# A change to a kernel

A Trainium2 kernel in raw Bass. Each change is traced through the code before it is run; then its result is given, and at the end why.

## The inputs

The reference program's inputs, by name, type and shape:

~~~text
x: float32 [4, 256, 256]
ctx_512: float32 [4, 256, 64]
mask_SxS2_bk1: bool [256, 256]
mask_BxS2_bf0: bool [4, 256]
L0_xattn_Wq: float32 [64, 64]
L0_xattn_bq: float32 [64]
L0_xattn_Wk: float32 [64, 64]
L0_xattn_bk: float32 [64]
L0_ffn_classifier_w: float32 [12, 256]
L0_ffn_e_score_correction_bias: float32 [12]
L0_ffn_gate_w: float32 [8, 128, 256]
L0_ffn_up_w: float32 [8, 128, 256]
L0_ffn_down_w: float32 [8, 256, 128]
L1_ffn_gate_w: float32 [256, 8]
L1_ffn_up_w: float32 [256, 1024]
L1_ffn_down_w: float32 [1024, 256]
L1_ffn_expert_weight: float32 [256, 256]
L1_ffn_ln_gamma: float32 [256]
L1_ffn_ln_beta: float32 [256]
L2_xattn_q_norm_w: float32 [256]
L2_xattn_k_norm_w: float32 [64]
L2_xattn_w_out: float32 [256, 256]
L2_ffn_Wgate: float32 [32, 256]
L2_ffn_Wg: float32 [32, 256, 128]
L2_ffn_Wu: float32 [32, 256, 128]
L2_ffn_Wd: float32 [32, 128, 256]
L3_ffn_gate_w: float32 [8, 256]
L3_ffn_expert_w: float32 [8, 256, 256]
L3_ffn_expert_b: float32 [8, 256]
~~~

## The kernel

This version passes the check below. Parts that the changes do not touch are left out, as marked.

~~~python
from contextlib import ExitStack
import numpy as np
import concourse.bass as bass
from concourse import mybir
F32 = mybir.dt.float32
F32R = mybir.dt.float32r
BF16 = mybir.dt.bfloat16
I32 = mybir.dt.int32
U8 = mybir.dt.uint8
U32 = mybir.dt.uint32
ALU = mybir.AluOpType
ACT = mybir.ActivationFunctionType
AX_X = mybir.AxisListType.X
P = 128
B, S, H = 4, 256, 256
TOK = B * S
TILES = TOK // P
HALF = TOK // 2
CTX = 64
EPS = 1e-5
ROOT_GUESS = float(0x5F3759DF)
MASKED = -3.0e38
TURN_BANKS = {"a": ((0, 2), (6, 7)), "f": ((0, 1), (2, 3)), "o": ((0, 1), (2, 3))}
SPREAD_BANK = 2
PROJECT_BANKS = (0, 1, 6, 7)
MAX_BANK = 0
ST_BANK = 2
OT_BANK, SUM_BANK = 6, 7
G_BANK, U_BANK, LOGIT_BANK = 4, 5, 7
ROUTED = (12, 8, 32, 8)
ROUTER_AT = (0, 12, 20, 52)
SENTINEL = -3.0e38
TAKEN = 3.0e38
class Chain:
    def __init__(self, eng, sem):
        self.eng, self.sem, self.n = eng, sem, 0
    def mark(self, ins):
        ins.then_inc(self.sem, 1)
        self.n += 1
    def join(self):
        self.eng.wait_ge(self.sem, self.n)
    def step(self, ins):
        self.mark(ins)
        self.join()
def product3(pe, out, parts, start, stop):
    ins = None
    for n, (Lh, Ll, Rh, Rl) in enumerate(parts):
        first, last = n == 0, n == len(parts) - 1
        pe.matmul(out, Lh, Rh, start=start and first, stop=False, skip_group_check=True)
        pe.matmul(out, Lh, Rl, start=False, stop=False, skip_group_check=True)
        ins = pe.matmul(out, Ll, Rh, start=False, stop=stop and last, skip_group_check=True)
    return ins
TURNS = ("f0", "a1", "f1", "a2", "o2", "f2", "a3", "f3")
def z_at(tag, n):
    return TILES * TURNS.index(tag) + n
def bank_at(tag, n):
    return 4 * TURNS.index(tag) + n
class Head:
    def __init__(self, D, causal, before, peer=None):
        self.D, self.causal = D, causal
        self.HJ = P // D
        self.KJ = self.HJ // 4
        self.R = 4 * D + 2
        self.scale = D ** -0.5
        self.steps = 2 * B
        self.units = self.steps * self.KJ
        self.chunks = 3 if causal else 4
        self.bufs = 4 if causal else 3
        self.tile = "c" if causal else "g"
        self.first = peer.first + peer.steps if peer else 0
        self.step0 = before.step0 + before.steps if before else 0
        self.unit0 = before.unit0 + before.units if before else 0
        self.chunk0 = before.chunk0 + before.units * before.chunks if before else 0
    def buf(self, n):
        return (self.first + n) % self.bufs
    def uses(self, n):
        return (self.first + n) // self.bufs + 1
    def q_sem(self, n):
        return f"a_{self.tile}q{self.buf(n)}"
    def k_sem(self, n):
        return f"a_{self.tile}k{self.buf(n)}"
    def m_sem(self, n):
        return f"a_{self.tile}m{self.buf(n)}"
def build(nc, a, out):
    ctx = ExitStack()
    with ctx:
        def sb(name, shape, dt=F32):
            return ctx.enter_context(nc.sbuf_tensor(name, list(shape), dt))
        sems = {}
        def sem(name):
            if name not in sems:
                sems[name] = ctx.enter_context(nc.semaphore(name))
            return sems[name]
        ps = ctx.enter_context(nc.psum_tensor("ps", [P, 8, 512], F32))
# ... lines 95 to 149 left out
        def pair_of(flat, at, rows=P, n=512):
            return flat[0:rows, at:at + 2 * n].rearrange("p (a b) -> p a b", a=2)
# ... lines 152 to 172 left out
        kst8 = nc.dram_tensor("kst8", [32, 8, TOK], F32).ap()
        kst16 = nc.dram_tensor("kst16", [64, 4, TOK], F32).ap()
        wsc = {L: nc.dram_tensor(f"wsc{L}", [ROUTED[L], TOK], F32).ap() for L in (0, 2)}
        def routers(L, j, parts=2):
            return router_s[:, j, 0:parts, ROUTER_AT[L]:ROUTER_AT[L] + ROUTED[L]]
# ... lines 178 to 180 left out
        NEXP = {0: 8, 1: 8, 2: 32}
        WCOLS = {0: 768, 1: 512, 2: 768}
        def units(hd):
            return range(hd.units + hd.KJ + 4)
        def stages(hd, s):
            return s, s - hd.KJ - 2, s - hd.KJ - 3, s - hd.KJ - 4
# ... lines 187 to 196 left out
        def b3(pair):
            return brow[:, pair // 2, (pair % 2) * 512:(pair % 2 + 1) * 512]
# ... lines 199 to 233 left out
            def experts(L):
                pk = a[f"experts{L}"]
                def raw_load(pair, eb):
                    sp.dma_start(raw[:, eb, 0:WCOLS[L]], pk[2 * pair + eb, :, :]).then_inc(sem(f"f{L}_raw{eb}"), 16)
                def row_load(pair, eb):
                    sp.dma_start(spread[:, eb, :].bitcast(F32), wsc[L][2 * pair + eb, :].partition_broadcast(P)
                                 ).then_inc(sem(f"f{L}_row{eb}"), 16)
                gated = L != 1
                if L == 0:
                    sp.wait_ge(sem("pads"), 1)
                if L > 0:
                    sp.wait_ge(sem(f"f{L-1}_split0"), NEXP[L - 1] // 2)
                    sp.wait_ge(sem(f"f{L-1}_split1"), NEXP[L - 1] // 2)
                raw_load(0, 0)
                raw_load(0, 1)
                if gated:
                    sp.wait_ge(sem(f"f{L}_wT"), 1)
                    sp.dma_start(wsc[L][:, :], wT[0:ROUTED[L], :]).then_inc(sem(f"f{L}_wsc"), 16)
                    sp.wait_ge(sem(f"f{L}_wsc"), 16)
                    row_load(0, 1)
                with sp.Fori(1, NEXP[L] // 2) as pair:
                    for eb in (0, 1):
                        sp.wait_ge(sem(f"f{L}_split{eb}"), pair)
                        raw_load(pair, eb)
                        if gated:
                            sp.wait_ge(sem(f"f{L}_hm"), pair * 4 + (2 * eb - 2))
                            row_load(pair, eb)
            def attention(L):
                hd = grouped[L]
                sp.wait_ge(sem("lo_ready"), bank_at(f"a{L}", 2))
                def step_load(n):
                    b, j = divmod(n, 2)
                    if n == 4:
                        sp.wait_ge(sem("lo_ready"), bank_at(f"a{L}", 4))
                    if n >= hd.bufs:
                        sp.wait_ge(sem("a_st1"), hd.unit0 + (n - hd.bufs + 1) * hd.KJ)
                    cols = slice(b * S, b * S + S)
                    for part, src in enumerate((zh, zl, zh, zl)):
                        sp.dma_start(stacked(hd, n, part * hd.D, (part + 1) * hd.D).bitcast(F32),
                                     src[:, j, cols].bitcast(F32)).then_inc(sem(hd.q_sem(n)), 16)
                for n in range(3):
                    step_load(n)
                for n in range(hd.steps):
                    sp.wait_ge(sem("a_mlo"), hd.step0 + n + 1)
                    for part in (0, 1):
                        row = 4 * hd.D + part
                        sp.dma_start(stacked(hd, n, row, row + 1).bitcast(F32),
                                     mT[0:2 * hd.HJ, n % 2, part, :].bitcast(F32)).then_inc(sem(hd.m_sem(n)), 16)
                    if 1 <= n < hd.steps - 2:
                        step_load(n + 2)
# ... lines 284 to 399 left out
            def experts(L):
                cols = WCOLS[L]
                n_pair = NEXP[L] // 2
                if L == 1:
                    pool.wait_ge(sem("k16_stored"), 64)
                if L > 0:
                    pool.wait_ge(sem(f"f{L-1}_down"), 2 * NEXP[L - 1])
                def split(pair, eb, peeled):
                    pool.wait_ge(sem(f"f{L}_raw{eb}"), 16 * (pair + 1))
                    if not peeled:
                        pool.wait_ge(sem(f"f{L}_down"), pair * 4 + (2 * eb - 2))
                    pool.tensor_tensor(wh[:, eb, 0:cols], raw[:, eb, 0:cols], one[:, :].broadcast_to([P, cols]),
                                       ALU.mult).then_inc(sem(f"f{L}_hi{eb}"), 1)
                    pool.wait_ge(sem(f"f{L}_hi{eb}"), pair + 1)
                    pool.tensor_tensor(wl[:, eb, 0:cols], raw[:, eb, 0:cols], wh[:, eb, 0:cols].bitcast(F32),
                                       ALU.subtract).then_inc(sem(f"f{L}_split{eb}"), 1)
                split(0, 0, True)
                split(0, 1, True)
                if L == 0:
                    tables()
                if L == 1:
                    rotation_tables()
                with pool.Fori(1, n_pair) as pair:
                    split(pair, 0, False)
                    split(pair, 1, False)
            def attention(L):
                hd, ks = grouped[L], (ks16 if grouped[L].causal else ks8)
                kst = kst16 if hd.causal else kst8
                pool.wait_ge(sem("lo_ready"), bank_at(f"a{L}", 2))
                if L == 1:
                    pool.wait_ge(sem("k8_stored"), 64)
                if L == 2:
                    pool.wait_ge(sem("k16_stored"), 64)
                def load(n):
                    b, j = divmod(n, 2)
                    if n >= hd.bufs:
                        pool.wait_ge(sem("a_st1"), hd.unit0 + (n - hd.bufs + 1) * hd.KJ)
                    pool.dma_start(ks[0:4 * hd.D, hd.buf(n), :].rearrange("r (k t) -> r k t", t=S).bitcast(F32),
                                   kst[:, j * hd.KJ:(j + 1) * hd.KJ, b * S:b * S + S]).then_inc(sem(hd.k_sem(n)), 16)
                    pool.dma_start(stacked(hd, n, 4 * hd.D, 4 * hd.D + 2).rearrange("r (h s) -> r h s", s=S).bitcast(F32),
                                   zeros[:, :, :].broadcast_to([2, hd.HJ, S])).then_inc(sem(hd.k_sem(n)), 16)
                def finish(n):
                    b, j = divmod(n, 2)
                    pool.wait_ge(sem("a_recip"), hd.step0 + n + 1)
                    v = att[:, n % 2, :, 0:hd.HJ * (hd.D + 1)].rearrange("p t (h d) -> p t h d", d=hd.D + 1)
                    r = attr[:, n % 2, :, 0:hd.HJ].rearrange("p t (h o) -> p t h o", o=1
                                                             ).broadcast_to([P, 2, hd.HJ, hd.D])
                    at = (slice(None), slice(2 * b, 2 * b + 2), slice(j * P, (j + 1) * P))
                    o = z[at] if hd.causal else attn[:, :, :]
                    pool.tensor_tensor(o.rearrange("p t (h d) -> p t h d", d=hd.D), v[:, :, :, 0:hd.D], r, ALU.mult
                                       ).then_inc(sem("z_ready" if hd.causal else "a_divided"), 1)
                    if not hd.causal:
                        done = n + 1 + (hd.steps if L == 3 else 0)
                        pool.wait_ge(sem("a_divided"), done)
                        pool.tensor_tensor(x[at], x[at], attn[:, :, :], ALU.add).then_inc(sem("a_done"), 1)
                        pool.wait_ge(sem("a_done"), done)
                for n in range(hd.bufs):
                    load(n)
                if L == 1:
                    keys()
                for n in range(hd.bufs, hd.steps):
                    load(n)
                    finish(n - hd.bufs)
                for n in range(hd.steps - hd.bufs, hd.steps):
                    finish(n)
            def queries():
                cut = "p (h d) -> p h d"
                for t in range(TILES):
                    pool.wait_ge(sem("a2_qn"), t + 1)
                    c.mark(pool.tensor_tensor(qsin[:, t, :].rearrange(cut, d=16)[:, :, 0:8],
                                       qn[:, t, :].rearrange(cut, d=16)[:, :, 8:16],
                                       rotation[:, 1, t % 2, :].rearrange(cut, d=16)[:, :, 0:8], ALU.mult))
                    pool.tensor_tensor(qsin[:, t, :].rearrange(cut, d=16)[:, :, 8:16],
                                       qn[:, t, :].rearrange(cut, d=16)[:, :, 0:8],
                                       rotation[:, 1, t % 2, :].rearrange(cut, d=16)[:, :, 8:16], ALU.mult
                                       ).then_inc(sem("a2_qs"), 1)
            experts(0)
            attention(1)
            experts(1)
            queries()
            attention(2)
            experts(2)
            attention(3)
            pool.wait_ge(sem("f2_down"), 2 * NEXP[2])
            for pair in range(4):
                eb = pair % 2
                pool.wait_ge(sem(f"f3_raw{eb}"), 16 * (pair // 2 + 1))
                if pair >= 2:
                    pool.wait_ge(sem("f3_y"), 8 * (pair - 1))
                pool.tensor_copy(wh[:, eb, :], raw[:, eb, :]).then_inc(sem(f"f3_hi{eb}"), 1)
                pool.wait_ge(sem(f"f3_hi{eb}"), pair // 2 + 1)
                pool.tensor_tensor(wl[:, eb, :], raw[:, eb, :], wh[:, eb, :].bitcast(F32),
                                   ALU.subtract).then_inc(sem(f"f3_split{eb}"), 1)
        @block.tensor
        def _(pe):
            def turn(tag, hf):
                pe.wait_ge(sem("z_ready"), z_at(tag, 4 * hf + 4))
                for j in (0, 1):
                    for q in range(4):
                        ins = pe.transpose(ps[:, TURN_BANKS[tag[0]][hf][j], q * P:(q + 1) * P],
                                           z[:, hf * 4 + q, j * P:(j + 1) * P], ident[:, :])
                    ins.then_inc(sem("turned"), 1)
            def attention0():
                pe.wait_ge(sem("l_ctxT"), 48)
                for m in (0, 1):
                    for hf in (0, 1):
                        pe.matmul(ps[0:CTX, 2 * m + hf, :], wqk[:, m, :], ctxT[:, hf * HALF:(hf + 1) * HALF],
                                  start=True, stop=True).then_inc(sem("a0_proj"), 1)
                pe.wait_ge(sem("a0_qk"), 4)
                for t in range(TILES):
                    b = t // 2
                    ins = pe.matmul(ps[:, 4 + t // 2, (t % 2) * S:(t % 2 + 1) * S], a0q[:, t * P:(t + 1) * P],
                                    a0k[:, b * S:(b + 1) * S], start=True, stop=True)
                    if t % 2:
                        ins.then_inc(sem("a0_scores"), 1)
            def logits(L, hf):
                pe.wait_ge(sem("lo_ready"), bank_at(f"f{L}", 2 * hf + 2))
                if L == 0:
                    pe.wait_ge(sem("router_split"), 1)
                E = ROUTED[L]
                for t in range(4 * hf, 4 * hf + 4):
                    tok = slice(t * P, (t + 1) * P)
                    o = ps[:, LOGIT_BANK, t * 2 * E:(t + 1) * 2 * E]
                    for j in (0, 1):
                        pe.matmul(o, zh[:, j, tok], routers(L, j), start=j == 0, stop=False, skip_group_check=True)
                        ins = pe.matmul(o[:, 0:E], zl[:, j, tok], routers(L, j, 1), start=False, stop=j == 1,
                                        skip_group_check=True)
                ins.then_inc(sem("logits"), 1)
            def experts(L):
                gated = L != 1
                n_pair = NEXP[L] // 2
                def up(eb, hf, bank, at, signal):
                    tok = slice(hf * HALF, (hf + 1) * HALF)
                    parts = [(wh[:, eb, at + k * P:at + (k + 1) * P], wl[:, eb, at + k * P:at + (k + 1) * P],
                              zh[:, k, tok], zl[:, k, tok]) for k in (0, 1)]
                    product3(pe, ps[:, bank, :], parts, True, True).then_inc(sem(signal), 1)
                def down(unit, eb, hf, first, last):
                    if L == 1 and first and hf == 0:
                        pe.wait_ge(sem("f1_moe_read"), 4)
                    pe.wait_ge(sem(f"f{L}_hl"), unit + 1)
                    at = WCOLS[L] - H
                    for hb in (0, 1):
                        cols = slice(at + hb * P, at + (hb + 1) * P)
                        ins = product3(pe, ps[:, 2 * hb + hf, :],
                                       [(wh[:, eb, cols], wl[:, eb, cols], hh[:, hf, :], hl[:, hf, :])], first, last)
                    ins.then_inc(sem(f"f{L}_down"), 1)
                def pair_units(pair, first, last):
                    for eb in (0, 1):
                        pe.wait_ge(sem(f"f{L}_split{eb}"), pair + 1)
                        for hf in (0, 1):
                            k = 2 * eb + hf
                            unit = pair * 4 + k
                            start = first and k == 0
                            if gated:
                                early = first and k < 2
# ... lines 555 to 589 left out
                def turn_weights(L):
                    E = ROUTED[L]
# ... lines 592 to 614 left out
            def attention(L):
                hd, ks = grouped[L], (ks16 if grouped[L].causal else ks8)
                D, KJ = hd.D, hd.KJ
# ... lines 618 to 626 left out
                def max_chunk(U, c):
                    n, k = divmod(U, KJ)
                    C = U * hd.chunks + c
                    if C >= 2:
                        pe.wait_ge(sem("a_max"), hd.chunk0 + C - 1)
                    out = ps[:, MAX_BANK + C % 2, :]
                    if not hd.causal:
                        st, hp = divmod(c, 2)
                        for i in (0, 1):
                            h = 4 * k + 2 * hp + i
                            ins = pe.matmul(out[:, i * S:(i + 1) * S], q_of(n, h, h + 1, st * P, st * P + P),
                                            k_of(n, k, 0, S), start=i == 0, stop=i == 1, skip_group_check=True)
                    elif c == 0:
                        for i in range(4):
                            h = 4 * k + i
                            pe.matmul(out[:, i * P:(i + 1) * P], q_of(n, h, h + 1, 0, P),
                                      k_of(n, k, 0, P), start=i == 0, stop=False, skip_group_check=True)
                        ins = pe.matmul(out, identb[:, :], mask_q[:, :], start=False, stop=True, skip_group_check=True)
                    else:
                        for i in (0, 1):
                            h = 4 * k + 2 * (c - 1) + i
                            pe.matmul(out[:, i * S:(i + 1) * S], q_of(n, h, h + 1, P, S),
                                      k_of(n, k, 0, S), start=i == 0, stop=False, skip_group_check=True)
                        ins = pe.matmul(out.rearrange("p (h t) -> p h t", t=S)[:, :, P:S], identb[:, :],
                                        mask_q[:, 0:S], start=False, stop=True, skip_group_check=True)
                    ins.then_inc(sem("a_rows"), 1)
# ... lines 653 to 672 left out
                def values(U):
                    n, k = divmod(U, KJ)
                    b, j = divmod(n, 2)
                    if U >= 2:
                        pe.wait_ge(sem("a_ot"), hd.unit0 + U - 1)
                    for tt in (0, 1):
                        pe.wait_ge(sem(f"a_e{tt}"), hd.unit0 + U + 1)
                        for h in range(4):
                            o = ps[32 * h:32 * h + 32, OT_BANK, U % 2 * S:U % 2 * S + S]
                            w = S
                            if hd.causal and tt == 1:
                                o, w = o[:, P:S], P
                            ins = pe.matmul(o, v[:, 2 * b + tt, j * KJ + k, :], e[:, U % 2, tt, h * w:(h + 1) * w],
                                            start=tt == 0, stop=tt == 1, skip_group_check=True)
                    ins.then_inc(sem("a_pv"), 1)
                def gather(U):
                    pe.wait_ge(sem("a_ot"), hd.unit0 + U + 1)
                    if U >= 1:
                        pe.wait_ge(sem("a_att"), hd.unit0 + U)
                    w = 4 * (D + 1)
                    for st in (0, 1):
                        ins = pe.matmul(ps[:, SUM_BANK, st * w:(st + 1) * w], ot[:, U % 2, st * P:st * P + P], sel[:, :],
                                        start=st == 0, stop=st == 1, skip_group_check=True)
                    ins.then_inc(sem("a_sum"), 1)
                def turn_max(n, gathered):
                    pe.wait_ge(sem("a_max"), hd.chunk0 + (n + 1) * KJ * hd.chunks)
                    if gathered:
                        pe.wait_ge(sem("a_att"), hd.unit0 + gathered)
                    pe.transpose(ps[0:2 * hd.HJ, SUM_BANK, 384:512],
                                 mx[:, n % 2, 0:2 * hd.HJ], ident[:, :]).then_inc(sem("a_mt"), 1)
                for s in units(hd):
                    mU, sU, vU, gU = stages(hd, s)
                    if mU < hd.units:
                        if mU % KJ == 0:
                            pe.wait_ge(sem(hd.q_sem(mU // KJ)), 64 * hd.uses(mU // KJ))
                            pe.wait_ge(sem(hd.k_sem(mU // KJ)), 32 * hd.uses(mU // KJ))
                        max_chunk(mU, 0)
                    if mU == KJ:
                        pe.wait_ge(sem("lo_ready"), bank_at(f"a{L}", 4))
                    if mU % KJ == 0 and 0 < mU <= hd.units:
                        turn_max(mU // KJ - 1, max(0, gU))
                    if 0 <= sU < hd.units:
                        if sU % KJ == 0:
                            pe.wait_ge(sem(hd.m_sem(sU // KJ)), 32 * hd.uses(sU // KJ))
                        scores(sU, 0)
                    if mU < hd.units:
                        max_chunk(mU, 1)
                    if 0 <= sU < hd.units:
                        scores(sU, 1)
                    if mU < hd.units:
                        max_chunk(mU, 2)
                    if 0 <= gU < hd.units:
                        pe.wait_ge(sem("a_mlo"), hd.step0 + min(mU // KJ, hd.steps))
                        gather(gU)
                    if mU < hd.units and hd.chunks == 4:
                        max_chunk(mU, 3)
                    if 0 <= vU < hd.units:
                        values(vU)
                    if s == 0:
                        turn(f"a{L}", 1)
                    tail = s - hd.units
                    if tail == 0:
                        pe.wait_ge(sem("a_max"), hd.chunk0 + hd.units * hd.chunks)
                    if L == 2:
                        if tail == 0:
                            turn("o2", 0)
                        if tail == 2:
                            project(0)
                        continue
                    if L == 1 and tail == 0:
                        turn_keys()
                    if tail == 3:
                        if L == 1:
                            pe.wait_ge(sem("k16_split"), 2)
                        turn(f"f{L}", 0)
            def attention_end(L):
                pe.wait_ge(sem("a_att"), grouped[L].unit0 + grouped[L].units)
            def turn_keys():
                pe.wait_ge(sem("kr_ready"), 2)
                for t in range(TILES):
                    ins = pe.transpose(ps[0:CTX, t // 4, (t % 4) * P:(t % 4 + 1) * P], kr[:, t, :], ident[:, :])
                ins.then_inc(sem("kr_turned"), 1)
            def project(hf):
                pe.wait_ge(sem("lo_ready"), bank_at("o2", 2 * hf + 2))
                for i in (2 * hf, 2 * hf + 1):
                    for t in (2 * i, 2 * i + 1):
                        tok = slice(t * P, (t + 1) * P)
                        parts = [(zh[:, j, tok], zl[:, j, tok], dense_h[:, 1, j, :], dense_l[:, 1, j, :])
                                 for j in (0, 1)]
                        ins = product3(pe, ps[:, PROJECT_BANKS[i], (t % 2) * H:(t % 2 + 1) * H], parts, True, True)
                    ins.then_inc(sem("o2_y"), 1)
            def experts3():
                for pair in range(4):
                    eb = pair % 2
                    pe.wait_ge(sem(f"f3_split{eb}"), pair // 2 + 1)
                    if pair == 0:
                        pe.wait_ge(sem("bias3_ready"), 32)
                    for t in range(TILES):
                        n = pair * TILES + t
                        if n >= 4:
                            pe.wait_ge(sem("f3_add"), n - 3)
                        tok = slice(t * P, (t + 1) * P)
                        o = ps[:, n % 4, :]
                        pe.matmul(o, ones2[:, :], b3(pair), start=True, stop=False, skip_group_check=True)
                        parts = [(zh[:, j, tok], zl[:, j, tok], wh[:, eb, j * 512:(j + 1) * 512],
                                  wl[:, eb, j * 512:(j + 1) * 512]) for j in (0, 1)]
                        product3(pe, o, parts, False, True).then_inc(sem("f3_y"), 1)
            attention0()
            pe.wait_ge(sem("l_ident"), 32)
            turn("f0", 0)
            logits(0, 0)
            turn("f0", 1)
            logits(0, 1)
            experts(0)
            turn("a1", 0)
            attention(1)
            attention_end(1)
            logits(1, 0)
            turn("f1", 1)
            logits(1, 1)
            experts(1)
            turn("a2", 0)
            attention(2)
            attention_end(2)
            turn("o2", 1)
            project(1)
            turn("f2", 0)
            logits(2, 0)
            turn("f2", 1)
            logits(2, 1)
            experts(2)
            turn("a3", 0)
            attention(3)
            attention_end(3)
            logits(3, 0)
            turn("f3", 1)
            logits(3, 1)
            experts3()
        @block.scalar
        def _(act):
            def split_hi(tag, hf):
                for j in (0, 1):
                    act.wait_ge(sem("turned"), bank_at(tag, 2 * hf + j + 1))
                    act.copy(zh[:, j, hf * HALF:(hf + 1) * HALF], ps[:, TURN_BANKS[tag[0]][hf][j], :]
                             ).then_inc(sem("hi_ready"), 1)
            def centre(src, dst, n, signal, D=None):
                act.wait_ge(sem("shift_ready"), n)
                for t in range(4, TILES):
                    o, i = dst[:, t, :], src[:, t, :]
                    if D:
                        o = o.rearrange("p (j d h) -> p j d h", j=2, d=D)
                        i = i.rearrange("p (j h d) -> p j d h", j=2, d=D)
                    act.activation(o, i, ACT.Identity, bias=shift[:, t - 4:t - 3], scale=rstd[:, t:t + 1]
                                   ).then_inc(sem(signal), 1)
            def attention0():
                act.wait_ge(sem("l_ctxT"), 48)
                for m, dst in ((0, a0q), (1, a0k)):
                    for hf in (0, 1):
                        act.wait_ge(sem("a0_proj"), 2 * m + hf + 1)
                        act.activation(dst[:, hf * HALF:(hf + 1) * HALF], ps[0:CTX, 2 * m + hf, :], ACT.Identity,
                                       bias=bqk[:, m:m + 1]).then_inc(sem("a0_qk"), 1)
                centre(x, z, 1, "a0_z")
                for t in range(TILES):
                    act.wait_ge(sem("a0_nmx"), t // 4 + 1)
                    act.activation(a0s[:, t, :], a0s[:, t, :], ACT.Exp, bias=nmx[:, t:t + 1],
                                   accum_out=rsum[:, t:t + 1]).then_inc(sem("a0_exp"), 1)
            def gate(L):
                if L != 1:
                    act.wait_ge(sem(f"f{L}_gd"), 1)
                    act.activation(gp[:, :, 0:ROUTED[L]], gp[:, :, 0:ROUTED[L]], ACT.Exp).then_inc(sem(f"f{L}_ge"), 1)
            def experts(L):
                gated = L != 1
                n_pair = NEXP[L] // 2
                def pair_units(pair, first):
                    for k in range(4):
                        hf = k % 2
                        unit = pair * 4 + k
                        early = first and k < 2
                        act.wait_ge(sem(f"f{L}_g" if gated else f"f{L}_u"), unit + 1)
                        if not early:
                            act.wait_ge(sem(f"f{L}_gu" if gated else f"f{L}_hm"), unit - 1)
                        act.activation(sg[:, hf, :], ps[:, G_BANK + 2 * hf if gated else G_BANK + hf, :],
                                       ACT.Silu if gated else ACT.Relu).then_inc(sem(f"f{L}_act"), 1)
                        if gated and first and k == 0:
# ... lines 857 to 873 left out
            def attention(L):
                hd = grouped[L]
                for s in units(hd):
                    mU, sU, vU, _ = stages(hd, s)
                    if mU % hd.KJ == 0 and 0 < mU <= hd.units:
                        n = mU // hd.KJ - 1
                        act.wait_ge(sem("a_mt"), hd.step0 + n + 1)
                        if n >= 2:
                            act.wait_ge(sem(hd.m_sem(n - 2)), 32 * hd.uses(n - 2))
                        act.copy(mT[0:2 * hd.HJ, n % 2, 0, :], ps[0:2 * hd.HJ, SUM_BANK, 384:512]
                                 ).then_inc(sem("a_mhi"), 1)
                    for tt in (0, 1):
                        if 0 <= sU < hd.units:
                            act.wait_ge(sem(f"a_st{tt}"), hd.unit0 + sU + 1)
                            if sU >= 2:
                                act.wait_ge(sem("a_pv"), hd.unit0 + sU - 1)
                            if hd.causal and tt == 1:
                                dst, src = e[:, sU % 2, 1, 0:512], ps[:, ST_BANK + 2, :]
                            else:
                                dst = e[:, sU % 2, tt, :].rearrange("p (a b) -> p a b", a=2)
                                src = ps[:, ST_BANK + 2 * tt:ST_BANK + 2 * tt + 2, :]
                            act.activation(dst, src, ACT.Exp, scale=hd.scale).then_inc(sem(f"a_e{tt}"), 1)
                    if 0 <= vU < hd.units:
                        act.wait_ge(sem("a_pv"), hd.unit0 + vU + 1)
                        if vU >= 2:
                            act.wait_ge(sem("a_sum"), hd.unit0 + vU - 1)
                        act.copy(ot[:, vU % 2, 0:S], ps[:, OT_BANK, vU % 2 * S:vU % 2 * S + S]
                                 ).then_inc(sem("a_ot"), 1)
                    tail = s - hd.units
                    if L == 2 and tail == 1:
                        split_hi("o2", 0)
                    if L == 1 and tail == 1:
                        act.wait_ge(sem("kr_turned"), 1)
                        act.copy(hi16.rearrange("p (a b) -> p a b", a=2), ps[0:CTX, 0:2, :]
                                 ).then_inc(sem("k16_split"), 1)
                    if L != 2 and tail == 3:
                        split_hi(f"f{L}", 0)
            attention0()
            split_hi("f0", 0)
            split_hi("f0", 1)
            gate(0)
            experts(0)
            split_hi("a1", 0)
            centre(x, z, 2, "z_ready", 8)
            split_hi("a1", 1)
            attention(1)
            split_hi("f1", 1)
            experts(1)
            centre(x, qn, 3, "a2_qn")
            split_hi("a2", 0)
            split_hi("a2", 1)
            attention(2)
            split_hi("o2", 1)
            split_hi("f2", 0)
            split_hi("f2", 1)
            gate(2)
            experts(2)
            split_hi("a3", 0)
            centre(x, z, 4, "z_ready", 8)
            split_hi("a3", 1)
            attention(3)
            split_hi("f3", 1)
            gate(3)
        @block.vector
        def _(dve):
            c = Chain(dve, sem("dve_step"))
            halves = (0, 1)
            def hand_over():
                dve.scalar_tensor_tensor(shift[:, :], mv[:, 4:8, 0], -1.0, rstd[:, 4:8], ALU.mult, ALU.mult
                                         ).then_inc(sem("shift_ready"), 1)
            def statistics(src, t0, t1):
                for t in range(t0, t1):
                    c.mark(dve.bn_stats(bst[:, t, :], src[:, t, :]))
                c.join()
                for t in range(t0, t1):
                    c.mark(dve.bn_aggr(mv[:, t, :], bst[:, t, :]))
                c.join()
            def roots(t0, t1, scale=1.0, add=EPS):
                tiles = slice(t0, t1)
                y, w, h = rstd[:, tiles], var[:, tiles], root[:, tiles]
                c.step(dve.tensor_scalar(w, mv[:, tiles, 1], scale, add, ALU.mult, ALU.add))
                c.step(dve.tensor_scalar(y.bitcast(I32), w.bitcast(I32), -0.5, ROOT_GUESS, ALU.mult, ALU.add))
                for _ in range(3):
                    c.step(dve.tensor_tensor(h, y, y, ALU.mult))
                    c.step(dve.scalar_tensor_tensor(h, h, -0.5, w, ALU.mult, ALU.mult))
                    c.step(dve.scalar_tensor_tensor(y, h, 1.5, y, ALU.add, ALU.mult))
            def centre(src, dst, t0, t1, signal, D=None):
                for t in range(t0, t1):
                    o, i = dst[:, t, :], src[:, t, :]
                    if D:
                        o = o.rearrange("p (j d h) -> p j d h", j=2, d=D)
                        i = i.rearrange("p (j h d) -> p j d h", j=2, d=D)
                    dve.tensor_scalar(o, i, mv[:, t, 0:1], rstd[:, t:t + 1],
                                      ALU.subtract, ALU.mult).then_inc(sem(signal), 1)
            def split_lo(tag, hf):
                for j in (0, 1):
                    tok = slice(hf * HALF, (hf + 1) * HALF)
                    dve.wait_ge(sem("hi_ready"), bank_at(tag, 2 * hf + j + 1))
                    dve.tensor_tensor(zl[:, j, tok], ps[:, TURN_BANKS[tag[0]][hf][j], :],
                                      zh[:, j, tok].bitcast(F32), ALU.subtract).then_inc(sem("lo_ready"), 1)
            def attention0():
                c.step(dve.memset(ones2f[:, :], 1.0))
                c.step(dve.tensor_copy(ones2[:, :], ones2f[:, :]))
                for hf in (0, 1):
                    dve.wait_ge(sem(f"l_x{hf}"), 16)
                    statistics(x, 4 * hf, 4 * hf + 4)
                roots(0, 8)
                centre(x, z, 0, 4, "a0_z")
                hand_over()
                dve.wait_ge(sem("l_mask"), 32)
                for b in range(B):
                    c.mark(dve.tensor_tensor(mask8[:, 2 * b:2 * b + 2, :].bitcast(U32), m1,
                                             m2[:, b:b + 1, :].broadcast_to([P, 2, S // 4]), ALU.bitwise_or))
                hidden = attn[:, :, :].rearrange("p a b -> p (a b)")
                c.mark(dve.memset(hidden, MASKED))
                for hf in (0, 1):
                    dve.wait_ge(sem("a0_z"), 4 * hf + 4)
                    tiles = slice(4 * hf, 4 * hf + 4)
                    for i in (2 * hf, 2 * hf + 1):
                        dve.wait_ge(sem("a0_scores"), i + 1)
                        c.mark(dve.scalar_tensor_tensor(a0s[:, 2 * i:2 * i + 2, :],
                                                        ps[:, 4 + i, :].rearrange("p (t s) -> p t s", s=S), CTX ** -0.5,
                                                        z[:, 2 * i:2 * i + 2, :], ALU.mult, ALU.mult))
                    c.join()
                    for t in range(4 * hf, 4 * hf + 4):
                        c.mark(dve.copy_predicated(a0s[:, t, :], mask8[:, t, :], hidden))
                    c.join()
                    c.step(dve.tensor_reduce(ga[:, tiles], a0s[:, tiles, :], AX_X, ALU.max))
                    dve.tensor_scalar(nmx[:, tiles], ga[:, tiles], -1.0, None, ALU.mult).then_inc(sem("a0_nmx"), 1)
            def weights0(hf):
                dve.wait_ge(sem("a0_exp"), 4 * hf + 4)
                c.step(dve.reciprocal(gb[:, 4 * hf:4 * hf + 4], rsum[:, 4 * hf:4 * hf + 4]))
                for t in range(4 * hf, 4 * hf + 4):
                    c.mark(dve.scalar_tensor_tensor(x[:, t, :], a0s[:, t, :], gb[:, t:t + 1], x[:, t, :],
                                                    ALU.mult, ALU.add))
                c.join()
            def choose(L, k, width):
                W = width + 8 - k
                for t in range(TILES):
                    c.mark(dve.max(g8[:, t, :], gs[:, t, 0:W]))
                c.join()
                if L == 3:
                    c.mark(dve.tensor_copy(ga[:, :], g8[:, :, 0]))
                c.step(dve.memset(g8[:, :, k:8], SENTINEL))
                for t in range(TILES):
                    c.mark(dve.match_replace(gr[:, t, 0:W], g8[:, t, :], gs[:, t, 0:W], TAKEN))
                c.join()
                c.step(dve.tensor_scalar(gr[:, :, 0:width], gr[:, :, 0:width], TAKEN, None, ALU.is_equal))
            def per_tile(v, n):
                return v[:, :].rearrange("p (t o) -> p t o", o=1).broadcast_to([P, TILES, n])
            def gate(L):
                E = ROUTED[L]
                dve.wait_ge(sem("logits"), 2 * L + 2)
# ... lines 1027 to 1120 left out
                base = z if L == 1 else x
                for i in (2 * hf, 2 * hf + 1):
                    dve.wait_ge(sem(f"f{L}_back"), i + 1)
                    o = base[:, 2 * i:2 * i + 2, :]
                    c.mark(dve.tensor_tensor(o, ps[:, 4 + i, :].rearrange("p (t d) -> p t d", d=H), o, ALU.add))
                c.join()
            def attention(L):
                hd = grouped[L]
                D, KJ, HJ, d1 = hd.D, hd.KJ, hd.HJ, hd.D + 1
                def maxima(U, ch):
                    n, k = divmod(U, KJ)
                    C = U * hd.chunks + ch
                    dve.wait_ge(sem("a_rows"), hd.chunk0 + C + 1)
                    if n >= 2 and U % KJ == 0 and ch == 0:
                        dve.wait_ge(sem("a_mt"), hd.step0 + n - 1)
                    bank = ps[:, MAX_BANK + C % 2, :]
                    if hd.causal:
                        w, st = (P, 0) if ch == 0 else (S, 1)
                        h0 = 4 * k + (0 if ch == 0 else 2 * (ch - 1))
                    else:
                        w, st, h0 = S, ch // 2, 4 * k + 2 * (ch % 2)
                    columns = mx[:, n % 2, 0:2 * HJ].rearrange("p (h st) -> p h st", st=2)
                    dve.tensor_reduce(columns[:, h0:h0 + 512 // w, st], bank.rearrange("p (h t) -> p h t", t=w),
                                      AX_X, ALU.max).then_inc(sem("a_max"), 1)
                def collect(U):
                    n, k = divmod(U, KJ)
                    if k == 0 and n >= 2:
                        if hd.causal:
                            dve.wait_ge(sem("z_ready"), z_at("o2", n - 1))
                        else:
                            dve.wait_ge(sem("a_divided"), n - 1 + (hd.steps if L == 3 else 0))
                    dve.wait_ge(sem("a_sum"), hd.unit0 + U + 1)
                    dve.tensor_copy(att[:, n % 2, :, k * 4 * d1:(k + 1) * 4 * d1],
                                    ps[:, SUM_BANK, 0:8 * d1].rearrange("p (t q) -> p t q", t=2)
                                    ).then_inc(sem("a_att"), 1)
                def invert(n):
                    dve.wait_ge(sem("a_att"), hd.unit0 + (n + 1) * KJ)
                    v = att[:, n % 2, :, 0:HJ * d1].rearrange("p t (h d) -> p t h d", d=d1)
                    dve.reciprocal(attr[:, n % 2, :, 0:HJ], v[:, :, :, D]).then_inc(sem("a_recip"), 1)
                for s in units(hd):
                    mU, _, _, gU = stages(hd, s)
                    tail = s - hd.units
                    if mU < hd.units:
                        maxima(mU, 0)
                    if mU % KJ == 0 and 0 < mU <= hd.units:
                        n = mU // KJ - 1
                        dve.wait_ge(sem("a_mhi"), hd.step0 + n + 1)
                        dve.tensor_tensor(mT[0:2 * HJ, n % 2, 1, :], ps[0:2 * HJ, SUM_BANK, 384:512],
                                          mT[0:2 * HJ, n % 2, 0, :].bitcast(F32), ALU.subtract
                                          ).then_inc(sem("a_mlo"), 1)
                    if mU < hd.units:
                        maxima(mU, 1)
                        maxima(mU, 2)
                    if 0 <= gU < hd.units:
                        collect(gU)
                    if mU < hd.units and hd.chunks == 4:
                        maxima(mU, 3)
                    if s == 1:
                        split_lo(f"a{L}", 1)
                    if 0 <= gU < hd.units and gU % KJ == KJ - 1:
                        invert(gU // KJ)
                    if L == 2:
                        if tail == 1:
                            split_lo("o2", 0)
                        if tail == 3:
                            project(0)
                            statistics(x, 0, 4)
                        if tail == 4:
                            roots(0, 4)
                        if tail == 5:
                            dve.wait_ge(sem("z_ready"), z_at("o2", TILES))
                            centre(x, z, 0, 4, "z_ready")
                        continue
                    if L == 1 and tail == 2:
                        dve.wait_ge(sem("k16_split"), 1)
                        dve.tensor_tensor(lo16.rearrange("p (a b) -> p a b", a=2), ps[0:CTX, 0:2, :],
                                          hi16.rearrange("p (a b) -> p a b", a=2).bitcast(F32), ALU.subtract
                                          ).then_inc(sem("k16_split"), 1)
                    before = hd.steps if L == 3 else 0
                    if tail == 0:
                        dve.wait_ge(sem("a_done"), before + 4)
                        statistics(x, 0, 4)
                    if tail == 1:
                        roots(0, 4)
                    if tail == 2:
                        centre(x, z, 0, 4, "z_ready")
                    if tail == 4:
                        split_lo(f"f{L}", 0)
                        dve.wait_ge(sem("a_done"), before + 6)
                        statistics(x, 4, 6)
                    if tail == 5:
                        roots(4, 6)
                    if tail == 6:
                        centre(x, z, 4, 6, "z_ready")
            def add_normalised(hf):
                for t in range(4 * hf, 4 * hf + 4):
                    c.mark(dve.scalar_tensor_tensor(z[:, t, :], z[:, t, :], mv[:, t, 0:1], gamma[:, :],
                                                    ALU.subtract, ALU.mult))
                c.join()
                if hf == 0:
                    dve.wait_ge(sem("beta_added"), 1)
                for t in range(4 * hf, 4 * hf + 4):
                    c.mark(dve.scalar_tensor_tensor(x[:, t, :], z[:, t, :], rstd[:, t:t + 1], x[:, t, :],
                                                    ALU.mult, ALU.add))
                c.join()
            def queries(hf):
                dve.wait_ge(sem("rotation_ready"), 6)
                dve.wait_ge(sem("a2_qn"), 4 * hf + 4)
                half = slice(4 * hf, 4 * hf + 4)
                by_tile = "p (b t) d -> p b t d"
                for st in (0, 1):
                    cb = rotation[:, 0, st:st + 1, :].broadcast_to([P, 2, H])
                    c.mark(dve.tensor_tensor(qc[:, half, :].rearrange(by_tile, t=2)[:, :, st],
                                             qn[:, half, :].rearrange(by_tile, t=2)[:, :, st], cb, ALU.mult))
                c.join()
            def add_rotated(hf):
                dve.wait_ge(sem("a2_qs"), 4 * hf + 4)
                for t in range(4 * hf, 4 * hf + 4):
                    order = "p (j h d) -> p j d h"
                    dve.tensor_tensor(z[:, t, :].rearrange("p (j d h) -> p j d h", j=2, d=16),
                                      qc[:, t, :].rearrange(order, j=2, d=16),
                                      qsin[:, t, :].rearrange(order, j=2, d=16), ALU.add
                                      ).then_inc(sem("z_ready"), 1)
            def project(hf):
                for i in (2 * hf, 2 * hf + 1):
                    dve.wait_ge(sem("o2_y"), i + 1)
                    o = x[:, 2 * i:2 * i + 2, :]
                    c.mark(dve.tensor_tensor(o, ps[:, PROJECT_BANKS[i], :].rearrange("p (t d) -> p t d", d=H), o,
                                             ALU.add))
                c.join()
# ... lines 1251 to 1260 left out
                                c.step(ins)
                            else:
                                ins.then_inc(sem("f3_add"), 1)
            attention0()
            for hf in halves:
                weights0(hf)
                statistics(x, 4 * hf, 4 * hf + 4)
            roots(0, 8)
            for hf in halves:
                centre(x, z, 4 * hf, 4 * hf + 4, "z_ready")
            for hf in halves:
                split_lo("f0", hf)
            gate(0)
            experts(0)
            def attention_input(L):
                sum_up(L - 1, 0)
                statistics(x, 0, 4)
                roots(0, 4)
                centre(x, z, 0, 4, "z_ready", 8)
                sum_up(L - 1, 1)
                split_lo(f"a{L}", 0)
                statistics(x, 4, 8)
                roots(4, 8)
                hand_over()
            def second_half(L):
                if L == 2:
                    statistics(x, 4, 8)
                    roots(4, 8)
                    centre(x, z, 4, 8, "z_ready")
                else:
                    dve.wait_ge(sem("a_done"), 16 if L == 3 else 8)
                    statistics(x, 6, 8)
                    roots(6, 8)
                    centre(x, z, 6, 8, "z_ready")
                split_lo(f"f{L}", 1)
                gate(L)
            attention_input(1)
            attention(1)
            second_half(1)
            experts(1)
            for hf in halves:
                sum_up(1, hf)
                statistics(z, 4 * hf, 4 * hf + 4)
            roots(0, 8)
            for hf in halves:
                add_normalised(hf)
                statistics(x, 4 * hf, 4 * hf + 4)
            roots(0, 8, 1.0 + EPS, EPS * EPS)
            centre(x, qn, 0, 4, "a2_qn")
            hand_over()
            queries(0)
            add_rotated(0)
            queries(1)
            split_lo("a2", 0)
            add_rotated(1)
            attention(2)
            split_lo("o2", 1)
            project(1)
            split_lo("f2", 0)
            second_half(2)
            experts(2)
            attention_input(3)
            attention(3)
            second_half(3)
            experts3()
def constants():
    i = np.arange(P)
    hide = np.where(i[None, :] > i[:, None], -1e30, 0.0).astype(np.float32)
    inv = 1.0 / 10000.0 ** (np.arange(0, 16, 2, dtype=np.float32) / 16)
    angle = np.outer(np.arange(S, dtype=np.float32), inv.astype(np.float32)).astype(np.float32)
    angle = np.concatenate([angle, angle], -1)
    cos, sin = np.cos(angle), np.sin(angle)
    sin[:, :8] *= -1.0
    turn = lambda v: np.ascontiguousarray(v.reshape(2, P, 16).transpose(1, 0, 2)).astype(np.float32)
    sel = {}
    for d in (8, 16):
        s = np.zeros((P, 4, d + 1), np.float32)
        for h in range(4):
            for r in range(d + 1):
                s[32 * h + r, h, r] = 1.0
        sel[d] = s.reshape(P, 4 * (d + 1))
    return {
        "ident": np.eye(P, dtype=np.float32), "hide": np.concatenate([hide, hide.T], axis=1),
        "cos": turn(cos), "sin": turn(sin), "sel8": sel[8], "sel16": sel[16],
    }
def kernel(**inp):
    import concourse.bacc as _bacc
    from concourse.bass_utils import run_bass_kernel_spmd as _run
    g = {k: np.asarray(v) for k, v in inp.items()}
    def rows(w):
        return w.reshape(2, P, -1).transpose(1, 0, 2)
    def packed(gate, up, down):
        flat = [w.reshape(-1, 2, P, P).transpose(0, 2, 1, 3).reshape(-1, P, 2 * P) for w in (gate, up) if w is not None]
        return np.concatenate(flat + [down], axis=2)
    by_kd = np.arange(CTX).reshape(8, 8).T.reshape(-1)
    arrays = dict(constants())
    arrays.update({
        "x": g["x"].reshape(TOK, H),
        "ctx": g["ctx_512"].reshape(TOK, CTX),
        "ctxP": g["ctx_512"].reshape(TOK, CTX).T[by_kd],
        "wqk": np.stack([g["L0_xattn_Wq"].T[by_kd], g["L0_xattn_Wk"].T[by_kd]], axis=1),
        "bqk": np.stack([g["L0_xattn_bq"], g["L0_xattn_bk"]], axis=1),
        "m1": np.ascontiguousarray(g["mask_SxS2_bk1"]).view(np.uint32),
        "m2": np.ascontiguousarray(g["mask_BxS2_bf0"]).view(np.uint32),
        "router": rows(np.concatenate([g["L0_ffn_classifier_w"].T, g["L1_ffn_gate_w"], g["L2_ffn_Wgate"].T,
                                       g["L3_ffn_gate_w"].T], axis=1)),
        "dense": np.stack([rows(g["L1_ffn_expert_weight"]), rows(g["L2_xattn_w_out"].T)], axis=1),
        "bias0": g["L0_ffn_e_score_correction_bias"],
        "bias3": g["L3_ffn_expert_b"],
        "gamma": g["L1_ffn_ln_gamma"], "beta": g["L1_ffn_ln_beta"],
        "qw": g["L2_xattn_q_norm_w"], "kw": g["L2_xattn_k_norm_w"],
        "experts0": packed(g["L0_ffn_gate_w"].transpose(0, 2, 1), g["L0_ffn_up_w"].transpose(0, 2, 1),
                           g["L0_ffn_down_w"].transpose(0, 2, 1)),
        "experts1": packed(None, g["L1_ffn_up_w"].reshape(H, 8, P).transpose(1, 0, 2),
                           g["L1_ffn_down_w"].reshape(8, P, H)),
        "experts2": packed(g["L2_ffn_Wg"], g["L2_ffn_Wu"], g["L2_ffn_Wd"]),
# ... lines 1377 to 1381 left out
    aps = {k[3:]: nc.dram_tensor(k, v.shape, mybir.dt.from_np(v.dtype), kind="ExternalInput").ap()
           for k, v in arrays.items()}
    out = nc.dram_tensor("out_x", (TOK, H), F32, kind="ExternalOutput").ap()
# ... lines 1385 to 1388 left out
~~~

## The check

Each version is built for the chip and then run in the instruction-level simulator with its race detector on. The run must end, and the outputs must be finite and agree with the reference within bounds. A version can fail by a data race, a semaphore race, a deadlock, NaN or inf, wrong values, a read of memory that it has not written, or a refusal by the build. The simulator fills memory that was never written with NaN and refuses most reads of bytes that still belong to an earlier tile.

## Change 1, to the kernel above

~~~diff
--- before.py
+++ after.py
@@ -22,7 +22,7 @@
 MASKED = -3.0e38
 TURN_BANKS = {"a": ((0, 2), (6, 7)), "f": ((0, 1), (2, 3)), "o": ((0, 1), (2, 3))}
 SPREAD_BANK = 2
-PROJECT_BANKS = (0, 1, 6, 7)
+PROJECT_BANKS = (0, 1, 6, 4)
 MAX_BANK = 0
 ST_BANK = 2
 OT_BANK, SUM_BANK = 6, 7
@@ -492,9 +492,9 @@
                                    ALU.subtract).then_inc(sem(f"f3_split{eb}"), 1)
         @block.tensor
         def _(pe):
-            def turn(tag, hf):
+            def turn(tag, hf, tiles=(0, 1)):
                 pe.wait_ge(sem("z_ready"), z_at(tag, 4 * hf + 4))
-                for j in (0, 1):
+                for j in tiles:
                     for q in range(4):
                         ins = pe.transpose(ps[:, TURN_BANKS[tag[0]][hf][j], q * P:(q + 1) * P],
                                            z[:, hf * 4 + q, j * P:(j + 1) * P], ident[:, :])
@@ -728,8 +728,8 @@
                         max_chunk(mU, 3)
                     if 0 <= vU < hd.units:
                         values(vU)
-                    if s == 0:
-                        turn(f"a{L}", 1)
+                    if s < 2:
+                        turn(f"a{L}", 1, (s,))
                     tail = s - hd.units
                     if tail == 0:
                         pe.wait_ge(sem("a_max"), hd.chunk0 + hd.units * hd.chunks)
@@ -795,8 +795,8 @@
             attention(2)
             attention_end(2)
             turn("o2", 1)
+            turn("f2", 0)
             project(1)
-            turn("f2", 0)
             logits(2, 0)
             turn("f2", 1)
             logits(2, 1)
@@ -965,8 +965,8 @@
                         i = i.rearrange("p (j h d) -> p j d h", j=2, d=D)
                     dve.tensor_scalar(o, i, mv[:, t, 0:1], rstd[:, t:t + 1],
                                       ALU.subtract, ALU.mult).then_inc(sem(signal), 1)
-            def split_lo(tag, hf):
-                for j in (0, 1):
+            def split_lo(tag, hf, tiles=(0, 1)):
+                for j in tiles:
                     tok = slice(hf * HALF, (hf + 1) * HALF)
                     dve.wait_ge(sem("hi_ready"), bank_at(tag, 2 * hf + j + 1))
                     dve.tensor_tensor(zl[:, j, tok], ps[:, TURN_BANKS[tag[0]][hf][j], :],
@@ -1175,8 +1175,8 @@
                         collect(gU)
                     if mU < hd.units and hd.chunks == 4:
                         maxima(mU, 3)
-                    if s == 1:
-                        split_lo(f"a{L}", 1)
+                    if s < 2:
+                        split_lo(f"a{L}", 1, (s,))
                     if 0 <= gU < hd.units and gU % KJ == KJ - 1:
                         invert(gU // KJ)
                     if L == 2:
@@ -1315,8 +1315,8 @@
             add_rotated(1)
             attention(2)
             split_lo("o2", 1)
+            split_lo("f2", 0)
             project(1)
-            split_lo("f2", 0)
             second_half(2)
             experts(2)
             attention_input(3)
~~~

### Trace

1. The hunks in order.
- `PROJECT_BANKS` goes from (0, 1, 6, 7) to (0, 1, 6, 4), so the fourth projection output moves from PSUM bank 7 to bank 4.
- PE `turn` gains `tiles=(0, 1)`, and only the listed j are turned.
- PE attention: at s == 0 it turned j = 0 and 1 of `a{L}` half 1 (banks 6, 7). Now j = 0 is turned at s = 0 and j = 1 at s = 1.
- PE tail of layer 2: `turn("f2", 0)` now precedes `project(1)`.
- DVE `split_lo` gains `tiles`.
- DVE attention: both j were split at s == 1. Now j = 0 is split at s = 0 and j = 1 at s = 1.
- DVE tail of layer 2: `split_lo("f2", 0)` now precedes `project(1)`.

2. Counts on `turned`, `hi_ready` and `lo_ready`. `ins.then_inc(sem("turned"), 1)` stands inside the j loop, so each tile gives one. For a2, `bank_at("a2", n)` = 4*3+n. Tile 0 of half 1 brings `turned` to 15 and tile 1 brings it to 16. ACT's `split_hi("a2", 1)` waits for 15 and 16 in that order. `split_lo` with tiles (0,) waits `hi_ready` 15 and with (1,) waits 16. `lo_ready` still reaches 15, then 16. In `split_lo`, `2 * hf + j + 1` uses the true j, so passing `(s,)` does not shift the thresholds.

3. Can the new blocking point at s = 0 form a cycle? PE at s = 0 runs max_chunk 0, 1, 2 (and 3 when not causal), then turns j = 0. The chunks wait `a_max` for C-1, and DVE runs all maxima of s = 0 before its new `split_lo`. The turn waits `z_ready` at z_at(tag, 8). For a2 those come from `add_rotated(1)`, which DVE finishes before `attention(2)`. For a1 and a3, DVE's `centre` gives four and ACT's `centre` gives four after `hand_over()`, which also precedes DVE attention. ACT then runs `split_hi` j = 0 and DVE goes on. The q and k loads of step 0 wait only `bank_at(a, 2)`. No cycle arises here.

4. s = 1. PE does the chunks of unit 1 and turns j = 1, while DVE does the maxima of unit 1 and then waits `hi_ready` +4. ACT sits in `split_hi(a, 1)` at j = 1 until PE's turn and has no earlier duty. The smallest KJ is for D = 16: HJ = 8, KJ = 2. PE's `if mU == KJ` wait for `bank_at(a, 4)` comes at s = 2 there, after DVE's s = 1. For D = 8, KJ = 4 and it comes at s = 4. SP waits the same value at n == 4; it issues steps 0 to 3 first, and those read tokens below 512 only. This completes too.

5. Does bank 7 have another user between s = 0 and s = 1? `turn_max` writes bank 7 at s = KJ or later, behind the `lo_ready` wait, and `gather` and `values` come later still. The earlier readers of banks 6 and 7 are `sum_up`, which reads `ps[:, 4 + i, :]`; it precedes the writes of z that the turn waits for. While ACT reads bank 6, PE may write banks 0/1. The Trainium skill's PSUM page makes a collision a matter of the same bank and quadrant, and these banks differ.

6. Does z change between the two turns? In layer 2, Pool's `finish(0)` writes z tiles 0 and 1, and it needs `a_recip`, hence `gather`, which PE issues after s = 1. The late turn reads tiles 4 to 7. Layers 1 and 3 write `attn` there, and DVE re-centres z only in the tail. What Pool's `keys()` touches is left out. The first write of zl half 1, now at s = 0, waits for `hi_ready`, which waits for a PE turn behind all old matmul reads of zl; the DMA reads of the previous attention were awaited by PE's q_sem waits.

7. The layer 2 tail on PE: `turn("o2", 1)`, `turn("f2", 0)`, `project(1)`. The f2 turn waits `z_ready` z_at("f2", 4) = 44. DVE supplies it in `centre(x, z, 0, 4, "z_ready")` at tail == 5. `range(hd.units + hd.KJ + 4)` gives tails 0 to 5 with KJ = 2, so that code is reached, and it waits only for Pool's o2 counts up to 40. Nothing in it depends on `project(1)`.

8. Banks of that turn are 0 and 1. `project(0)` wrote them, and DVE's `project(0)` read them at tail 3 with `c.join()`, ahead of the centre at tail 5. The o2 half 0 splits are older: PE's `project(0)` waits `lo_ready` 18. Banks 0 and 1 are free.

9. ACT `split_hi("f2", 0)` can now run beside PE `project(1)`. It writes `zh[:, j, 0:HALF]`. `project(1)` uses i = 2, 3, so t = 4 to 7, tokens 512 to 1023. DVE's `split_lo("f2", 0)` writes zl tokens 0 to 511. `project(0)`, which reads the lower tokens, precedes the turn on PE, and the skill's TensorE page says matmuls start and complete in program order. The halves are disjoint.

10. DVE order: `split_lo("o2", 1)`, `split_lo("f2", 0)`, `project(1)`. The f2 split needs `hi_ready` 21 and 22, from ACT after `turned` 21 and 22, and PE makes those before `project(1)`. PE `project(1)` needs `lo_ready` 20, given by the first split. DVE then waits `o2_y` 3 and 4. There is no cycle. In the old PE order, DVE splitting first would have hung; both sides moved together.

11. A protection is lost. `logits(2, 0)` waits `bank_at("f2", 2)` = 22, which used to imply that DVE had read the projection. Now 22 comes before that read. Could logits overwrite the result? `LOGIT_BANK` = 7, and E = 32 gives 8*64 = 512 columns, the full bank. With the old table, i = 3 would sit in bank 7; the new table has 6 and 4, so neither is written. Bank 7's last reader, `collect`, is covered by `attention_end`.

12. Is bank 4 free at `project(1)`? Scores of the causal layer use banks 2, 3 and 4. ACT reads bank 4 in the exp that increments `a_e1`, which PE waits in `values`, before `gather` and the tail. Bank 6 is read by the copy that increments `a_ot`, awaited in `gather`. DVE reads bank 6 after `o2_y` 3 while PE writes bank 4: different banks. Both sides index `PROJECT_BANKS[i]`, and each half of the bank starts its own group with all its parts finished before the next start.

13. The next writers of banks 4 and 6 are in `experts(2)`, partly left out. Before them PE runs `turn("f2", 1)`, which waits z_ready 48, from DVE's centre in `second_half(2)`, after `project(1)` joined. That same wait covers z tiles 4 to 7: DVE rewrites them after `o2_y` 4, hence after `turn("o2", 1)` read them. Banks 2 and 3 were read by the o2 splits, and PE waited for 20.

14. Weighing: no fault is found. The riskiest new access is `logits(2, 0)` running ahead of DVE's read of the projection, closed by `PROJECT_BANKS = (0, 1, 6, 4)` against `LOGIT_BANK` = 7. Second is the DVE wait at s = 0, closed by PE's turn of tile 0 in the same s. The version is expected to pass; the left-out lines carry the remaining doubt.

Verdict before the run: it passes the check (chance of passing: 90 in 100).

### Result

The version passed the check.

## Why change 1 passed

A near version failed with a data race:

~~~text
PsumBankConflict: PSUM bank conflict (core 0): DVE READ(ps) and the earlier PE WRITE(ps) both use PSUM bank 7, partitions 0-31, and nothing orders them: the earlier instruction is PE instruction #1958 and engine DVE is only synchronized with PE instructions through #1942.
Prior Instruction I-3447 :  PE Matmult out=[dt.float32@ps_set+3776:[[4096, 128], [1, 32]]] in=[dt.float32r@router_s_set+140:[[240, 128], [1, 32]], dt.float32r@zl_set+1408:[[2048, 128], [1, 128]]] start_tensor_calc=False stop_tensor_calc=True tile_size=(128, 128) tile_position=(0, 0)  update:S[logits]++1
[cut]
~~~

From that version to this one:

~~~diff
--- before.py
+++ after.py
@@ -23,5 +23,5 @@
 TURN_BANKS = {"a": ((0, 2), (6, 7)), "f": ((0, 1), (2, 3)), "o": ((0, 1), (2, 3))}
 SPREAD_BANK = 2
-PROJECT_BANKS = (0, 1, 6, 7)
+PROJECT_BANKS = (0, 1, 6, 4)
 MAX_BANK = 0
 ST_BANK = 2
~~~

The riskiest place is the layer 2 tail. PE's `logits(2, 0)` waits for `lo_ready` at `bank_at("f2", 2)` = 22. In the passing kernel DVE ran `project(1)` before `split_lo("f2", 0)`, so 22 also meant that the projection had been read. The change swaps those two, so 22 now arrives before DVE's read, and `logits` orders nothing against it.

What keeps this right is `PROJECT_BANKS = (0, 1, 6, 4)`: DVE's late reads are in banks 6 and 4, while `LOGIT_BANK` is 7.

The near version kept `(0, 1, 6, 7)`. Its message names a PE matmul that ends with `S[logits]++1`. The output offset 3776 is 192 past bank 7's start at 3584, which is t = 3 of `logits(2, 0)` with 2*32 columns per tile. The other side is a DVE read of bank 7, very likely `project(1)` at i = 3; the message does not print that instruction.

The deciding rule is in the message and the skill's PSUM page: two engines on one bank and quadrant must be ordered. Here the logits also fall on columns that DVE still has to read.

Bank 4 is free by then: ACT's exp read of it increments `a_e1`, which PE awaits in `values`. After `logits(2, 0)`, which writes only bank 7, PE waits for `z_ready` 48, and that follows DVE's joined `project(1)`.

On a chip. No chip run of this version is shown, and a pass in the simulator leaves that open.

The trace in hindsight. The forecast was right. Step 11 decided it: it saw that `lo_ready` 22 no longer covers the projection's read, and that bank 4 instead of 7 removes the clash; the near run confirms this.

Step 10 is false in "In the old PE order, DVE splitting first would have hung". There PE's `project(1)` needs only `lo_ready` 20, given by `split_lo("o2", 1)`, and `turn("f2", 0)` needs `z_ready` 44, given at tail 5. PE would reach the turn, and DVE's split would be released.

Step 3 is also false in saying that the q and k loads of step 0 wait only for `bank_at(a, 2)`: before its loads Pool also waits for `k8_stored` 64 in layer 1 and for `k16_stored` 64 in layer 2. The change does not touch those waits.

Step 12 took the score banks from ACT's reads, since `scores` is left out, and step 13 rests on partly left-out `experts`. The pass settles both doubts for the simulator only.

To carry over. When a consumer's read is moved behind the increment that a later PSUM writer waits for, check which bank and quadrant that writer uses; where they are the same, the wait no longer covers the read, so it needs another bank or quadrant, or another ordering.
